# A change to a kernel

A Trainium2 kernel in raw Bass. Each change is traced through the code before it is run; then its result is given, and at the end why.

## The inputs

The reference program's inputs, by name, type and shape:

~~~text
x: float32 [64, 32, 128]
ctx_2048: float32 [64, 257, 256]
L0_xattn_w_qkv: float32 [384, 128]
L0_xattn_w_proj: float32 [128, 128]
L0_xattn_b_proj: float32 [128]
L0_attn_time_maa_x: float32 [1, 1, 128]
L0_attn_time_maa_w: float32 [1, 1, 128]
L0_attn_time_maa_k: float32 [1, 1, 128]
L0_attn_time_maa_v: float32 [1, 1, 128]
L0_attn_time_maa_r: float32 [1, 1, 128]
L0_attn_time_maa_g: float32 [1, 1, 128]
L0_attn_time_maa_w1: float32 [128, 160]
L0_attn_time_maa_w2: float32 [5, 32, 128]
L0_attn_time_decay: float32 [1, 1, 128]
L0_attn_time_decay_w1: float32 [128, 64]
L0_attn_time_decay_w2: float32 [64, 128]
L0_attn_time_faaaa: float32 [16, 8]
L0_attn_W_r: float32 [128, 128]
L0_attn_W_k: float32 [128, 128]
L0_attn_W_v: float32 [128, 128]
L0_attn_W_g: float32 [128, 128]
L0_attn_W_o: float32 [128, 128]
L0_attn_ln_w: float32 [128]
L0_attn_ln_b: float32 [128]
L0_ffn_gate_w: float32 [128, 8]
L0_ffn_Wg: float32 [8, 128, 352]
L0_ffn_Wu: float32 [8, 128, 352]
L0_ffn_Wd: float32 [8, 352, 128]
L0_ffn_Sg: float32 [128, 176]
L0_ffn_Su: float32 [128, 176]
L0_ffn_Sd: float32 [176, 128]
~~~

## The kernel

This version passes the check below. Parts that the changes do not touch are left out, as marked.

~~~python
from contextlib import ExitStack
import concourse.bass as bass
from concourse import mybir
F32 = mybir.dt.float32
F32R = mybir.dt.float32r
ALU = mybir.AluOpType
ACT = mybir.ActivationFunctionType
AX = mybir.AxisListType
BF16 = mybir.dt.bfloat16
I32 = mybir.dt.int32
P = 128
C = 128
B = 64
N = 32
NT = B * N // P
BLK = 512
NB = B * N // BLK
TPB = BLK // P
SPB = BLK // N
# ... lines 20 to 28 left out
TM = 32
TD = 64
E = 8
# ... lines 32 to 47 left out
def perceiver_layer(nc, t, out):
# ... lines 49 to 51 left out
    with ExitStack() as whole:
        def sem(name):
            return whole.enter_context(nc.semaphore(name))
        def sb(name, shape, scope=whole):
            return scope.enter_context(nc.sbuf_tensor(name, shape, F32))
        psum = whole.enter_context(nc.psum_tensor("psum", [P, 8, BLK], F32))
        bank = [psum[:, i, :] for i in range(8)]
# ... lines 59 to 71 left out
        same_head = sb("same_head", [P, P])
# ... lines 73 to 76 left out
        mix_w2_last = sb("mix_w2_last", [TD + TM, C])[TD:TD + TM, :]
        decay_w1 = sb("decay_w1", [P, TD])
        decay_w2 = sb("decay_w2", [TD, C])
        w_time = sb("w_time", [P, 5, C])
# ... lines 81 to 102 left out
        def ln_vector(v, which, x_ready=None):
            at = NB * which
            def centre(n):
# ... lines 106 to 109 left out
                v.wait_ge(s_ln_sum, at + n + 1)
                nc.vector.tensor_scalar(ln_negmean[:, tiles], ln_sum[:, tiles], -1.0 / C, None, ALU.mult).then_inc(s_ln_negmean, 1)
                v.wait_ge(s_ln_negmean, at + n + 1)
# ... lines 113 to 115 left out
            def variance(n):
                tiles = slice(TPB * n, TPB * n + TPB)
                v.wait_ge(s_ln_sq, at + n + 1)
                nc.vector.tensor_reduce(ln_sqsum[:, tiles], x_sq[:, tiles, :], AX.X, ALU.add).then_inc(s_ln_sqsum, 1)
                v.wait_ge(s_ln_sqsum, at + n + 1)
                nc.vector.tensor_scalar(ln_var[:, tiles], ln_sqsum[:, tiles], 1.0 / C, LN_EPS,
                                        ALU.mult, ALU.add).then_inc(s_ln_var, 1)
            def normalise_rows(n):
                tiles = slice(TPB * n, TPB * n + TPB)
                v.wait_ge(s_ln_rstd, at + n + 1)
                nc.vector.tensor_tensor(x_cen[:, tiles, :], x_cen[:, tiles, :],
                                        ln_rstd[:, tiles].unsqueeze(2).broadcast_to([P, TPB, C]),
                                        ALU.mult).then_inc(s_ln_norm, 1)
            centre(0)
            for n in range(NB):
                if n + 1 < NB:
                    centre(n + 1)
                variance(n)
# ... lines 134 to 141 left out
        def ln_scalar_evacuate(act, which, banks, blocks):
            for n in blocks:
                act.wait_ge(s_ln_turned, NB * which + n + 1)
                nc.scalar.copy(ln_T[:, BLK * n:BLK * n + BLK], bank[banks[n % 2]][:]).then_inc(s_ln_T, 1)
# ... lines 146 to 159 left out
        with ExitStack() as scope:
# ... lines 161 to 182 left out
            pT = sb("pT", [P, 2, 2, BLK], scope)
            pT_own = sb("pT_own", [P, 2, BLK], scope)
# ... lines 185 to 234 left out
            def own_rows(n, q):
                r = q % 2
                return v_own_pairs[64 * r:64 * r + N, SPB // 2 * n + q // 2:SPB // 2 * (n + 1):2, :]
# ... lines 238 to 260 left out
            def _(sp):
# ... lines 262 to 289 left out
                sp.dma_start(decay_w1[:], t["L0_attn_time_decay_w1"]).then_inc(s_time_w_in, 16)
                sp.dma_start(decay_w2[:], t["L0_attn_time_decay_w2"]).then_inc(s_time_w_in, 16)
                for k, name in enumerate(["W_r", "W_k", "W_v", "W_g", "W_o"]):
                    sp.dma_start(w_time[:, k, :], t["L0_attn_" + name]).then_inc(s_time_w_in, 16)
                for k, name in enumerate(["time_maa_x", "time_maa_w", "time_maa_k", "time_maa_v", "time_maa_r",
# ... lines 295 to 300 left out
                def expert_weights(turn):
                    if turn == 1:
                        sp.dma_start(w_gate[:], t["L0_ffn_Wg"].rearrange("e h i -> h e i")).then_inc(s_ffn_w_in, 16)
                    elif turn == 2:
                        sp.dma_start(w_up[:], t["L0_ffn_Wu"].rearrange("e h i -> h e i")).then_inc(s_ffn_w_in, 16)
                    elif turn == 3:
                        for k, (start, size) in enumerate(expert_chunks(I)):
                            sp.dma_start(w_down[:].rearrange("p (e k c) -> p e k c", e=E, c=C)[0:size, :, k, :],
                                         t["L0_ffn_Wd"][:, start:start + size, :].rearrange("e i c -> i e c")).then_inc(s_ffn_w_in, 16)
                    else:
# ... lines 311 to 313 left out
                        for k, (start, size) in enumerate(expert_chunks(IS)):
# ... lines 315 to 330 left out
            def _(pool):
# ... lines 332 to 359 left out
                g.tensor_copy(same_head[:].rearrange("p (h d) -> p h d", h=H),
# ... lines 361 to 363 left out
                def ready_q(b, par):
                    n = b // SPB if isinstance(b, int) else None
# ... lines 366 to 370 left out
                    g.tensor_tensor(q_heads[:, par], qT[:, queries_of(b)].unsqueeze(1).broadcast_to([P, HG, N]),
                                    head_in_group_scaled[:].unsqueeze(2).broadcast_to([P, HG, N]), ALU.mult)
                    g.tensor_copy(kT[:, par, NCTX - 1:KEYS], k_own[:, bass.ds(b, 1), :].rearrange("p a n -> p (a n)")).then_inc(s_ready_q, 1)
                def ready_v(b, u):
# ... lines 375 to 380 left out
                    g.tensor_tensor(v_now[:, u // 2], v_own[:, bass.ds(b * (C // 2), C)].unsqueeze(1).broadcast_to([P, 2, C]),
                                    own_row[:].unsqueeze(2).broadcast_to([P, 2, C]), ALU.mult).then_inc(s_ready_v, 2)
                def spread(b, par):
# ... lines 384 to 386 left out
                    g.tensor_tensor(inv_spread[:, par].rearrange("p (g h d) -> p g h d", g=G, h=HG),
                                    quad_of[:].unsqueeze(1).unsqueeze(3).broadcast_to([P, G, HG, D]),
                                    inv_sum[:, par].unsqueeze(2).unsqueeze(3).broadcast_to([P, G, HG, D]),
                                    ALU.mult).then_inc(s_spread, 1)
                def normalise(b, par):
                    pool.wait_ge(s_o_rows, b + 1)
                    g.tensor_tensor(o_masked[:], o_rows[:, par, 0:P].rearrange("p (h n) -> p h n", h=HG),
                                    head_in_group[:].unsqueeze(2).broadcast_to([P, HG, N]), ALU.mult).then_inc(s_o_steps, 1)
# ... lines 395 to 400 left out
                    g.tensor_tensor(attn_T[:, queries_of(b)], o_sum[:], o_rows[:, par, P:P + N], ALU.mult).then_inc(s_attn, 1)
# ... lines 402 to 422 left out
            def _(act):
                def projected(n):
                    act.wait_ge(s_proj, 3 * n + 1)
                    nc.scalar.copy(qT[:, BLK * n:BLK * n + BLK], bank[2][:]).then_inc(s_qT, 1)
                    act.wait_ge(s_proj, 3 * n + 2)
                    nc.scalar.copy(k_own[:, SPB * n:SPB * n + SPB, 0:N],
# ... lines 429 to 486 left out
            def _(pe):
# ... lines 488 to 493 left out
                def project(n):
                    cols = slice(BLK * n, BLK * n + BLK)
# ... lines 496 to 507 left out
                    for k in range(TPB):
                        last = pe.matmul(bank[4 + n % 2][:, C * k:C * k + C], ln_T[:, BLK * n + P * k:BLK * n + P * k + P],
# ... lines 510 to 513 left out
                for n in range(NB):
                    project(n)
                def keys(b, u):
# ... lines 517 to 534 left out
                def values(b, u, par):
# ... lines 536 to 543 left out
                    for c in range(KC):
                        for gr in range(G):
                            rows = slice(N * gr, N * gr + N)
                            pe.matmul(O_OUT[rows, :], v_in[:, u, c, rows],
                                      pT[:, par, gr // 2, P * (2 * (gr % 2) + c):P * (2 * (gr % 2) + c) + P],
                                      start=(c == 0), stop=False, skip_group_check=True)
                    for gr in range(G):
                        rows = slice(N * gr, N * gr + N)
                        pe.matmul(O_OUT[rows, :], v_now[0:OWN_ROWS, u // 2, par, rows],
# ... lines 553 to 556 left out
                keys(0, 0)
                keys(1, 1)
                pe.wait_ge(s_masks_dve, 2)
                def step(b, u):
                    par = u % 2
                    if exists(b):
# ... lines 563 to 569 left out
                        for gr in range(G):
                            rows = slice(N * gr, N * gr + N)
                            last = pe.matmul(bank[S_BANK[gr]][:, 0:KEYS],
                                             q_heads[rows, par].rearrange("p h n -> p (h n)"),
                                             kT[rows, par, :], start=True, stop=True)
                        last.then_inc(s_scores, 1)
                    if exists(b - 1):
# ... lines 577 to 581 left out
                        elif b == 1:
# ... lines 583 to 585 left out
                    if exists(b + 2):
                        keys(b + 2, (u + 2) % NSLOT)
# ... lines 588 to 597 left out
                for n in range(NB):
# ... lines 599 to 601 left out
                    for k in range(TPB):
                        last = pe.matmul(bank[n % 2][:, C * k:C * k + C], attn_T[:, BLK * n + P * k:BLK * n + P * k + P],
# ... lines 604 to 606 left out
            def _(v):
# ... lines 608 to 611 left out
                nc.vector.tensor_scalar(head_in_group_scaled[:], head_in_group[:], float(D) ** -0.5, None,
                                        ALU.mult).then_inc(s_masks_dve, 1)
# ... lines 614 to 616 left out
                nc.vector.tensor_scalar(same_head_mean[:], same_head[:], 1.0 / D, None, ALU.mult).then_inc(s_masks_dve, 1)
# ... lines 618 to 638 left out
                        if not first(b, 3):
                            v.wait_ge(s_pv, b - 2)
                        nc.vector.tensor_copy(pT[:, 1 - par, 1, :], bank[PT_BANK[1]]).then_inc(s_pT1_out, 1)
                        v.wait_ge(s_own_T, b)
                        nc.vector.tensor_copy(pT_own[0:OWN_ROWS, 1 - par, :], OWN_BANK[0:OWN_ROWS, :]).then_inc(s_own_out, 1)
                over_sequences(v, step)
                for n in range(NB):
                    v.wait_ge(s_proj_out, n + 1)
                    tiles = slice(TPB * n, TPB * n + TPB)
                    nc.vector.tensor_tensor(x_sq[:, tiles, :], bank[n % 2][:].rearrange("p (t c) -> p t c", c=C),
                                            b_rows[:].unsqueeze(1).broadcast_to([P, TPB, C]), ALU.add).then_inc(s_proj_bias, 1)
                    v.wait_ge(s_proj_bias, n + 1)
                    nc.vector.tensor_tensor(x_res[:, tiles, :], x_res[:, tiles, :], x_sq[:, tiles, :], ALU.add).then_inc(s_x1, 1)
        w_split = {(name, part): whole.enter_context(nc.sbuf_tensor(f"{name}_{part}", shape, F32R))
                   for name, shape in (("gate", [P, E, I]), ("up", [P, E, I]), ("shared_gate", [P, IS]), ("shared_up", [P, IS]))
                   for part in ("high", "low")}
        s_w_high = sem("s_w_high")
        s_w_low = sem("s_w_low")
        def weight_parts(name, e):
            routed, shared = {"gate": (w_gate, ws_gate), "up": (w_up, ws_up)}[name]
            if e < E:
                return routed[:, e, :], w_split[name, "high"][:, e, :], w_split[name, "low"][:, e, :]
            return shared[:], w_split["shared_" + name, "high"][:], w_split["shared_" + name, "low"][:]
        splits = [(name, e) for e in range(E + 1) for name in ("gate", "up")]
# ... lines 663 to 669 stand in the diff
            diff = tile("diff", [P, 2, BLK])
            mixed_x = tile("mixed_x", [P, BLK])
            mix_hidden = tile("mix_hidden", [P, BLK])
# ... lines 673 to 685 stand in the diff
            y_norm, y_affine, y_gated, decay_exp = [x_cen[:, TPB * k:TPB * k + TPB, :].rearrange("p t c -> p (t c)")
                                                    for k in range(4)]
            names = """s_params_turned s_params s_centre s_diff s_mixed_x s_hidden s_hidden_out
                s_mix s_mix_out s_mixed s_dhidden s_dexp s_decay
                s_recep s_key s_value s_gate s_decayed s_pair s_part s_y
                s_y_cen s_y_sq s_var s_y_log s_y_rstd s_y_norm s_y_affine s_y_gated s_out s_x2""".split()
            (s_params_turned, s_params, s_centre, s_diff, s_mixed_x, s_hidden, s_hidden_out,
# ... lines 693 to 739 stand in the diff
                g = nc.gpsimd
                ln_gpsimd(pool, 1)
                g.memset(gn_eps[:], GN_EPS)
                g.tensor_tensor(centre[:], ident[:], same_head_mean[:], ALU.subtract).then_inc(s_centre, 1)
# ... lines 744 to 775 stand in the diff
                        if n:
                            pool.wait_ge(s_out, n)
                        g.tensor_tensor(y_gated[:], y_affine[:], gate[:, par], ALU.mult).then_inc(s_y_gated, 1)
            @block.scalar
            def _(act):
                ln_scalar_square(act, 1, range(NB - 1))
                ln_scalar_evacuate(act, 1, (0, 1), [0])
                ln_scalar_square(act, 1, [NB - 1])
                ln_scalar_evacuate(act, 1, (0, 1), range(1, NB))
                act.wait_ge(s_params_turned, 1)
                nc.scalar.copy(params[:], bank[2][:, 0:NPAR]).then_inc(s_params, 1)
                for s in order:
                    n = s[1]
                    par = n % 2
                    if s[0] == "hidden":
                        act.wait_ge(s_hidden, n + 1)
                        if n:
                            act.wait_ge(s_mix, 5 * n)
# ... lines 794 to 801 stand in the diff
                        elif s[2] == "r":
                            if n >= 2:
                                act.wait_ge(s_pair, lag_no(n - 1, 0))
                            nc.scalar.copy(recep[:, par], source).then_inc(s_recep, 1)
                        elif s[2] == "k":
                            if n >= 2:
                                act.wait_ge(s_pair, lag_no(n - 1, 0))
                            nc.scalar.copy(key[:, par], source).then_inc(s_key, 1)
                        elif s[2] == "v":
                            if n >= 2:
                                act.wait_ge(s_part, lag_no(n - 1, 0))
                            nc.scalar.copy(value[:, par], source).then_inc(s_value, 1)
                        elif s[2] == "decay2":
                            nc.scalar.activation(decay_exp[:], source, ACT.Exp,
# ... lines 816 to 830 stand in the diff
                        if n:
                            act.wait_ge(s_y_norm, n)
                        nc.scalar.copy(y_cen[:], Y).then_inc(s_y_cen, 1)
                        if n:
                            act.wait_ge(s_var, n)
                        nc.scalar.activation(y_sq[:], Y, ACT.Square).then_inc(s_y_sq, 1)
                    elif s[0] == "variance":
                        act.wait_ge(s_var, n + 1)
                        act.wait_ge(s_centre, 1)
                        if n:
                            act.wait_ge(s_y_norm, n)
                        nc.scalar.activation(y_rstd[:], POST, ACT.Ln, bias=gn_eps[:]).then_inc(s_y_log, 1)
                        act.wait_ge(s_y_log, n + 1)
                        nc.scalar.activation(y_rstd[:], y_rstd[:], ACT.Exp, scale=-0.5).then_inc(s_y_rstd, 1)
                    elif s[0] == "norm":
                        act.wait_ge(s_y_norm, n + 1)
                        if n:
                            act.wait_ge(s_y_gated, n)
                        nc.scalar.activation(y_affine[:], y_norm[:], ACT.Identity, scale=params[:, PAR_LN_W:PAR_LN_W + 1],
                                             bias=params[:, PAR_LN_B:PAR_LN_B + 1]).then_inc(s_y_affine, 1)
            @block.tensor
            def _(pe):
# ... lines 853 to 871 stand in the diff
                    if s[0] == "hidden":
                        pe.wait_ge(s_mixed_x, n + 1)
                        if n == 0:
# ... lines 875 to 881 stand in the diff
                        f = s[2]
                        m = mix_no(n, f)
                        pe.wait_ge(s_hidden_out, n + 1)
                        if m >= 2:
                            pe.wait_ge(s_mix_out, m - 1)
                        rows = slice(TM * f, TM * f + TM)
# ... lines 888 to 910 stand in the diff
                            pe.wait_ge(s_centre, 1)
                            if n:
                                pe.wait_ge(s_y_sq, n)
                        pe.wait_ge(s_part, lag_no(n, lag) + 1)
                        pe.matmul(Y.rearrange(SEQ, n=N)[:, :, lag:N], centre[:],
                                  part[:, lag_no(n, lag) % RING, 0:SPB * (N - lag)].rearrange(SEQ, n=N - lag),
                                  start=(lag == 0), stop=(lag == N - 1)).then_inc(s_y, 1)
                    elif s[0] == "variance":
                        pe.wait_ge(s_y_sq, n + 1)
                        if n:
                            pe.wait_ge(s_x2, n)
                        pe.matmul(POST, same_head_mean[:], y_sq[:], start=True, stop=True).then_inc(s_var, 1)
                    elif s[0] == "output":
                        pe.wait_ge(s_y_log, n + 1)
                        pe.wait_ge(s_y_gated, n + 1)
                        for k in range(TPB):
                            last = pe.matmul(POST[:, C * k:C * k + C], y_gated[:, P * k:P * k + P], w_time[:, W_O, :],
                                             start=True, stop=True)
                        last.then_inc(s_out, 1)
            @block.vector
            def _(v):
                ln_vector(v, 1)
                v.wait_ge(s_params, 1)
                for s in order:
                    n = s[1]
                    par = n % 2
                    cols = slice(BLK * n, BLK * n + BLK)
                    if s[0] == "shift":
                        v.wait_ge(s_ln_T, NB + n + 1)
                        x = ln_T[:, cols].rearrange(SEQ, n=N)
                        dx = diff[:, par].rearrange(SEQ, n=N)
                        if n >= 2:
                            v.wait_ge(s_mix_out, 5 * (n - 1))
                        nc.vector.tensor_tensor(dx[:, :, 1:N], x[:, :, 0:N - 1], x[:, :, 1:N], ALU.subtract)
                        nc.vector.tensor_scalar(dx[:, :, 0:1], x[:, :, 0:1], -1.0, None, ALU.mult).then_inc(s_diff, 1)
                        v.wait_ge(s_diff, n + 1)
                        if n:
# ... lines 948 to 954 stand in the diff
                        v.wait_ge(s_mix, m + 1)
                        if m >= 2:
                            v.wait_ge(s_mixed, m - 1)
                        nc.vector.scalar_tensor_tensor(mix_part[:, m % 2, :], bank[MIX[m % 2]], params[:, k:k + 1],
                                                       diff[:, par], ALU.add, ALU.mult).then_inc(s_mix_out, 1)
                    elif s[0] == "pair":
                        lag = s[2]
                        if lag == 0:
# ... lines 963 to 990 stand in the diff
                        v.wait_ge(s_y_rstd, n + 1)
# ... lines 992 to 998 stand in the diff
                                                POST.rearrange("p (t c) -> p t c", c=C), ALU.add).then_inc(s_x2, 1)
        w_flat = {key: w[:].rearrange("p e i -> p (e i)") for key, w in w_split.items() if key[0] in ("gate", "up")}
        x_rows = nc.dram_tensor("x_rows", (TOKENS, C), F32, kind="Internal").ap()
        y_rows = nc.dram_tensor("y_rows", (P + TOP * TOKENS + NTILE * SLOTS, C), F32, kind="Internal").ap()
        x_rows_tiles = x_rows.rearrange("(t p) c -> p t c", p=P)
        y_rows_tiles = y_rows[P:P + TOP * TOKENS, :].rearrange("(m t p) c -> p m t c", p=P, m=TOP)
        with ExitStack() as scope:
            def tile(name, shape, dtype=F32):
                return scope.enter_context(nc.sbuf_tensor(name, shape, dtype))
            NTK = TOP * NT
            CHUNK = 8
            NCHUNK = NTK // CHUNK
            NXS = 11
            NYS = 12
            GROUP = 8
            PIECES = expert_chunks(IS)
            DOWN = expert_chunks(I)
            rank = tile("rank", [P, E])
            segment = tile("segment", [P, E, NT])
            ahead = tile("ahead", [P, P], BF16)
            all_ones = tile("all_ones", [P, P], BF16)
            row_no = tile("row_no", [P, P], BF16)
            tile_no = tile("tile_no", [P, NTILE], BF16)
            tile_no_e = tile("tile_no_e", [1, NTILE, E])
# ... lines 1023 to 1060 left out
            sh_silu = tile("sh_silu", [P, 2, BLK])
            sh_up = tile("sh_up", [P, 2, BLK])
            sh_hidden = tile("sh_hidden", [P, NB, len(PIECES), BLK])
# ... lines 1064 to 1068 left out
            y_in = [w[:].rearrange("p e i -> p (e i)")[:, BLK * TOP * k:BLK * TOP * (k + 1)]
                    .rearrange("p (m t c) -> p m t c", m=TOP, t=TPB) for w in (w_gate, w_up) for k in range(2)]
            rest = 2 * TOP * BLK
# ... lines 1072 to 1137 left out
            def _(pool):
# ... lines 1139 to 1143 left out
                def low_part(n):
                    cols = slice(BLK * n, BLK * n + BLK)
                    pool.wait_ge(s_ln_T, 2 * NB + n + 1)
                    pool.wait_ge(s_x_high, n + 1)
                    g.tensor_tensor(x_low[:, cols], ln_T[:, cols], x_high[:, cols].bitcast(F32), ALU.subtract).then_inc(s_x_low, 1)
                def shared_hidden(n):
                    for k, (start, size) in enumerate(PIECES):
# ... lines 1151 to 1153 left out
                        g.tensor_tensor(sh_hidden[0:size, n, k, :], sh_silu[0:size, q % 2, :], sh_up[0:size, q % 2, :],
                                        ALU.mult).then_inc(s_sh_hidden, 1)
                def token_part(c):
                    k = slice(CHUNK * c, CHUNK * c + CHUNK)
                    pool.wait_ge(s_tile_hot, c + 1)
                    g.tensor_tensor(tile_token[:, k, :], tile_hot[:, k, :],
                                    token_tile_no[:, k].unsqueeze(2).broadcast_to([P, CHUNK, NTILE]),
                                    ALU.mult).then_inc(s_tile_token, 1)
# ... lines 1162 to 1190 left out
                def gather(i):
                    slot = i % NXS
                    if i >= NXS:
                        pool.wait_ge(s_xs_turned, i - NXS + 1)
                    g.indirect_dma_start(xs[:, slot, :], None, x_rows,
                                         bass.IndirectOffsetOnAxis(ap=source_row[:, i:i + 1].bitcast(mybir.dt.uint32),
                                                                   axis=0)).then_inc(s_xs[slot], 16)
                def scatter(i):
                    slot = i % NYS
                    pool.wait_ge(s_ex_out, i + 1)
                    g.indirect_dma_start(y_rows, bass.IndirectOffsetOnAxis(ap=dest_row[:, i:i + 1].bitcast(mybir.dt.uint32), axis=0),
                                         ys[:, slot, :], None).then_inc(s_ys[slot], 16)
# ... lines 1203 to 1213 left out
            def _(act):
                def evacuate(n):
                    cols = slice(BLK * n, BLK * n + BLK)
# ... lines 1217 to 1219 left out
                def shared_parts(n):
                    for k, (start, size) in enumerate(PIECES):
# ... lines 1222 to 1273 left out
            def _(pe):
                pe.wait_ge(s_ffn_w_in, 16 * FFN_W_DMAS)
                pe.wait_ge(s_w_high, len(splits))
                pe.wait_ge(s_w_low, len(splits))
# ... lines 1278 to 1284 left out
                def shared_product(out, name, start, size, n):
                    _, high, low = weight_parts(name, E)
                    cols = slice(BLK * n, BLK * n + BLK)
                    pe.matmul(out, high[:, start:start + size], x_high[:, cols], start=True, stop=False)
                    pe.matmul(out, high[:, start:start + size], x_low[:, cols], start=False, stop=False)
                    return pe.matmul(out, low[:, start:start + size], x_high[:, cols], start=False, stop=True)
                def shared_up(n):
                    pe.wait_ge(s_x_low, n + 1)
                    for k, (start, size) in enumerate(PIECES):
# ... lines 1294 to 1300 left out
                def shared_down(n):
                    pe.wait_ge(s_sh_hidden, len(PIECES) * (n + 1))
                    for k in range(TPB):
                        for c, (start, size) in enumerate(PIECES):
# ... lines 1305 to 1345 left out
                def owners(first):
                    return nc.values_load_multi_w_load_instructions(
                        tile_owner[0:1, first:min(first + GROUP, NTILE)], engines=(mybir.EngineType.PE,), min_val=0, max_val=E - 1,
                        skip_runtime_bounds_check_because="a sum of at most E - 1 ones, clamped")[1]
# ... lines 1350 to 1357 left out
                def expert_product(out, name, i, col):
                    cols = bass.ds(col, I)
                    pe.matmul(out, xs_high[:, i % 2, :], w_flat[name, "high"][:, cols], start=True, stop=False)
                    pe.matmul(out, xs_high[:, i % 2, :], w_flat[name, "low"][:, cols], start=False, stop=False)
                    return pe.matmul(out, xs_low[:, i % 2, :], w_flat[name, "high"][:, cols], start=False, stop=True)
# ... lines 1363 to 1370 left out
                def turn_hidden(i):
# ... lines 1372 to 1374 left out
                    for c, (start, size) in enumerate(DOWN):
                        last = pe.transpose(HT_BANK[0:size, P * c:P * c + P], ex_hidden[:, i % 2, start:start + size], ident[:])
                    last.then_inc(s_ex_turned, 1)
                def expert_down(i, col):
# ... lines 1379 to 1381 left out
                    for c, (start, size) in enumerate(DOWN):
# ... lines 1383 to 1402 left out
            def _(v):
# ... lines 1404 to 1416 left out
                step(nc.vector.tensor_tensor(is_best[:], is_best[:], ranks, ALU.mult))
                step(nc.vector.tensor_reduce(best_rank[:], is_best[:], AX.X, ALU.max))
                step(nc.vector.tensor_tensor(hot[:, 0], is_best[:], over_experts(best_rank), ALU.is_equal))
                step(nc.vector.scalar_tensor_tensor(others[:], hot[:, 0], -3e38, LOGITS, ALU.mult, ALU.add))
                step(nc.vector.tensor_reduce(second[:], others[:], AX.X, ALU.max))
                step(nc.vector.tensor_tensor(is_second[:], others[:], over_experts(second), ALU.is_equal))
                step(nc.vector.tensor_tensor(is_second[:], is_second[:], ranks, ALU.mult))
# ... lines 1424 to 1426 left out
                step(nc.vector.tensor_tensor(gap[:], second[:], best[:], ALU.subtract))
                assert done[0] == TOP_GAP
                v.wait_ge(s_counts, 1)
                step(nc.vector.tensor_tensor_scan(reach[:].rearrange("p e t -> p (e t)"), segment[:].rearrange("p e t -> p (e t)"),
                                                  TOTAL, 0.0, ALU.mult, ALU.add))
                step(nc.vector.tensor_scalar(padded[:], reach[:, :, NT - 1], float(SLOTS - 1), None, ALU.add))
                step(nc.vector.tensor_scalar(tiles_of[:], padded[:], 7, None, ALU.arith_shift_right))
                step(nc.vector.tensor_tensor_scan(tiles_end[:], segment[:, 0, 1:1 + E], tiles_of[:], 0.0, ALU.mult, ALU.add))
                step(nc.vector.tensor_tensor(base[:], tiles_end[:], tiles_of[:], ALU.subtract))
                step(nc.vector.scalar_tensor_tensor(place[:], base[:].unsqueeze(1).broadcast_to([P, NT, E]), float(SLOTS),
                                                    reach[:].rearrange("p e t -> p t e"), ALU.mult, ALU.add))
                step(nc.vector.tensor_tensor(place[:], place[:], BEFORE, ALU.add))
                step(nc.vector.tensor_tensor(chosen[:], hot[:], place[:].unsqueeze(1).broadcast_to([P, TOP, NT, E]), ALU.mult))
# ... lines 1440 to 1461 left out
                step(nc.vector.scalar_tensor_tensor(spare_dest[:], INVERSE, 0.0, spare_row[:], ALU.is_equal, ALU.mult))
                step(nc.vector.tensor_tensor(dest_row[:], spare_dest[:], INVERSE, ALU.add))
                assert done[0] == TOP_DEST
                def low_part(i):
# ... lines 1466 to 1468 left out
                    nc.vector.tensor_tensor(xs_low[:, i % 2, :], bank[XT_BANK[i % 2]][:, 0:P], xs_high[:, i % 2, :].bitcast(F32),
                                            ALU.subtract).then_inc(s_xs_low, 1)
                def hidden(i):
# ... lines 1472 to 1475 left out
                    nc.vector.tensor_tensor(ex_hidden[:, i % 2, :], ex_silu[:, i % 2, :], bank[U_BANK[i % 2]][:, 0:I],
                                            ALU.mult).then_inc(s_ex_hidden, 1)
# ... lines 1478 to 1483 left out
                for i in range(NTILE + 2):
                    if i + 1 < NTILE:
                        low_part(i + 1)
                    if i < NTILE:
                        hidden(i)
# ... lines 1489 to 1493 left out
                step(nc.vector.tensor_tensor(prob[:, 1], gap_exp[:], prob[:, 0], ALU.mult))
                assert done[0] == TOP_PROB
                for n in range(NB):
                    rows = x_res[:, TPB * n:TPB * n + TPB, :]
                    v.wait_ge(s_sh_down, n + 1)
                    nc.vector.tensor_tensor(rows, bank[SH_DOWN[n]].rearrange("p (t c) -> p t c", c=C), rows,
                                            ALU.add).then_inc(s_sh_added, 1)
                v.wait_ge(s_sh_added, NB)
                for n in range(NB):
                    v.wait_ge(s_x_in[n], 16 + 16 * TOP)
                    for k in range(TPB):
                        row = x_res[:, TPB * n + k, :]
                        last = nc.vector.scalar_tensor_tensor(row, y_in[n][:, 0, k, :], prob[:, 0, TPB * n + k:TPB * n + k + 1],
                                                              row, ALU.mult, ALU.add)
                    last.then_inc(s_y_first, 1)
                    v.wait_ge(s_y_first, n + 1)
                    for k in range(TPB):
                        row = x_res[:, TPB * n + k, :]
                        last = nc.vector.scalar_tensor_tensor(row, y_in[n][:, 1, k, :], prob[:, 1, TPB * n + k:TPB * n + k + 1],
                                                              row, ALU.mult, ALU.add)
# ... lines 1514 to 1521 left out
def kernel(**inputs):
# ... lines 1523 to 1528 left out
    for name in _INS:
        a = _np.ascontiguousarray(inputs[name])
        arrays[f"in_{name}"] = a
        handles[name] = nc.dram_tensor(f"in_{name}", a.shape, _mybir.dt.from_np(a.dtype), kind="ExternalInput").ap()
    out = nc.dram_tensor("out_0", (B, N, C), F32, kind="ExternalOutput").ap()
# ... lines 1534 to 1536 left out
~~~

## The check

Each version is built for the chip and then run in the instruction-level simulator with its race detector on. The run must end, and the outputs must be finite and agree with the reference within bounds. A version can fail by a data race, a semaphore race, a deadlock, NaN or inf, wrong values, a read of memory that it has not written, or a refusal by the build. The simulator fills memory that was never written with NaN and refuses most reads of bytes that still belong to an earlier tile.

## Change 1, to the kernel above

~~~diff
--- before.py
+++ after.py
@@ -663,7 +663,8 @@
         with ExitStack() as scope:
             def tile(name, shape):
                 return sb(name, shape, scope)
-            RING = 3
+            RING = 4
+            AHEAD = 2
             params = tile("params", [P, NPAR])
             gn_eps = tile("gn_eps", [P, 1])
             centre = tile("centre", [P, C])
@@ -673,13 +674,13 @@
             small_hidden = tile("small_hidden", [TD + TM, BLK])
             decay_hidden, mix_hidden_last = small_hidden[0:TD, :], small_hidden[TD:TD + TM, :]
             mix_part = tile("mix_part", [P, 2, BLK])
-            mixed = tile("mixed", [P, 2, 5, BLK])
+            mixed = tile("mixed", [P, 5, BLK])
             decay = tile("decay", [P, 2, BLK])
             recep = tile("recep", [P, 2, BLK])
             key = tile("key", [P, 2, BLK])
             gate = tile("gate", [P, 2, BLK])
             value = tile("value", [P, 2, BLK])
-            decayed = tile("decayed", [P, RING, BLK])
+            decayed = tile("decayed", [P, 2, BLK])
             pair = tile("pair", [P, RING, BLK])
             part = tile("part", [P, RING, BLK])
             y_cen, y_sq, y_rstd = [x_sq[:, TPB * k:TPB * k + TPB, :].rearrange("p t c -> p (t c)") for k in range(3)]
@@ -693,47 +694,57 @@
              s_mix, s_mix_out, s_mixed, s_dhidden, s_dexp, s_decay,
              s_recep, s_key, s_value, s_gate, s_decayed, s_pair, s_part, s_y,
              s_y_cen, s_y_sq, s_var, s_y_log, s_y_rstd, s_y_norm, s_y_affine, s_y_gated, s_out, s_x2) = [sem(n) for n in names]
-            s_prod = sem("s_prod")
+            s_project = sem("s_project")
+            s_sum = sem("s_sum")
             HIDDEN, HIDDEN_LAST, MIX = bank[0], bank[1], (2, 3)
-            PROD, Y, POST = (4, 5), bank[6], bank[7]
-            SEQ, WITHIN = "p (s n) -> p s n", N
-            MIX_ORDER = (1, 3, 2, 0, 4)
+            PROJECT, SUM, Y, POST = (0, 1), (4, 5), bank[6], bank[7]
+            SEQ = "p (s n) -> p s n"
+            MIX_ORDER = (0, 3, 1, 2, 4)
+            PROJECT_ORDER = ("decay1", "r", "k", "decay2", "v", "g")
+            READ_BY = ("decay1", "k", "v", "r", "g")
+            LAGS = N * NB
             def mix_no(n, f):
                 return 5 * n + MIX_ORDER.index(f)
-            def mixing(n):
-                return [("hidden", n)] + [("mix", n, f) for f in MIX_ORDER]
+            def project_no(n, k):
+                return 6 * n + PROJECT_ORDER.index(k)
+            def project_bank(n, k):
+                return bank[PROJECT[project_no(n, k) % 2]]
             def lag_no(n, lag):
                 return N * n + lag
-            order = [("shift", 0)] + mixing(0)
-            for n in range(NB):
-                order += [("project", n, "r"), ("project", n, "k")]
-                if n:
-                    order += [("part", n - 1, N - 1), ("y", n - 1, N - 2)]
-                order += [("project", n, "v"), ("pair", n, 0)]
-                if n:
-                    order += [("y", n - 1, N - 1), ("centre", n - 1)]
-                order += [("project", n, "decay1"), ("pair", n, 1), ("part", n, 0), ("project", n, "decay2"), ("project", n, "g")]
-                for lag in range(2, N):
-                    order += [("pair", n, lag), ("part", n, lag - 1), ("y", n, lag - 2)]
-                    if n:
-                        order += [(name, n - 1) for name, when in (("variance", 2), ("norm", 4), ("gated", 5), ("output", 7))
-                                  if lag == when]
-                    if n + 1 < NB:
-                        if lag == 3:
-                            order.append(("shift", n + 1))
-                        if lag in (5, 7, 8, 10, 11, 13):
-                            order.append(mixing(n + 1)[(5, 7, 8, 10, 11, 13).index(lag)])
-            order += [("part", NB - 1, N - 1), ("y", NB - 1, N - 2), ("y", NB - 1, N - 1)]
-            order += [(name, NB - 1) for name in ("centre", "variance", "norm", "gated", "output")]
-            split_at = {("pair", q // 5, 3 * (q % 5) + 1): q for q in range(len(splits))}
-            prod_no = {}
-            for s in order:
-                if s[0] == "project":
-                    prod_no[(s[2], s[1])] = len(prod_no)
-                elif s[0] == "pair":
-                    prod_no[s] = len(prod_no)
-            def prod_bank(key_):
-                return bank[PROD[prod_no[key_] % 2]]
+            def decayed_no(n, lag):
+                return (N - 2) * n + lag - 2
+            order = [("shift", 0), ("hidden", 0)]
+            for f in MIX_ORDER:
+                order += [("mix", 0, f), ("mix_part", 0, f), ("mixed", 0, f)]
+                if f == 3:
+                    order.append(("project", 0, "decay1"))
+                if f == 1:
+                    order += [("project", 0, "r"), ("project", 0, "k")]
+                if f == 2:
+                    order += [("project", 0, "decay2"), ("project", 0, "v")]
+            order.append(("project", 0, "g"))
+            mix_slot = {6 + k: f for k, f in enumerate(MIX_ORDER)}
+            project_slot = {10: ("decay1",), 11: ("r",), 12: ("k", "decay2"), 13: ("v",), 14: ("g",)}
+            for step in range(-AHEAD, LAGS + N):
+                n, slot = step // N, step % N
+                for kind, at in (("sum", step), ("y", step - 3), ("pair", step + AHEAD), ("part", step - 1), ("decayed", step + AHEAD + 1)):
+                    if 0 <= at < LAGS and (kind != "decayed" or at % N >= 2):
+                        order.append((kind, at // N, at % N))
+                if n >= 1:
+                    order += [(kind, n - 1) for kind, when in (("centre", 2), ("variance", 4), ("norm", 5), ("gated", 7), ("output", 9),
+                                                               ("residual", 10)) if slot == when]
+                if step >= 0 and step % 3 == 2 and step // 3 < len(splits):
+                    order.append(("split", step // 3))
+                if step >= 0 and n + 1 < NB:
+                    if slot == 2:
+                        order.append(("shift", n + 1))
+                    if slot == 4:
+                        order.append(("hidden", n + 1))
+                    if slot in mix_slot:
+                        order.append(("mix", n + 1, mix_slot[slot]))
+                    if slot - 1 in mix_slot:
+                        order += [("mix_part", n + 1, mix_slot[slot - 1]), ("mixed", n + 1, mix_slot[slot - 1])]
+                    order += [("project", n + 1, k) for k in project_slot.get(slot, ())]
             block = scope.enter_context(nc.Block())
             @block.gpsimd
             def _(pool):
@@ -744,32 +755,18 @@
                 for s in order:
                     n = s[1]
                     par = n % 2
-                    if s[0] == "mix":
+                    if s[0] == "mixed":
                         f = s[2]
                         m = mix_no(n, f)
                         pool.wait_ge(s_mix_out, m + 1)
-                        if n >= 2:
-                            pool.wait_ge(s_prod, prod_no[("pair", n - 2, N - 1)] + 1)
-                        g.tensor_tensor(mixed[:, par, f, :], mix_part[:, m % 2, :],
+                        if n:
+                            pool.wait_ge(s_project, project_no(n - 1, READ_BY[f]) + 1)
+                        g.tensor_tensor(mixed[:, f, :], mix_part[:, m % 2, :],
                                         ln_T[:, BLK * n:BLK * n + BLK], ALU.add).then_inc(s_mixed, 1)
-                    elif s[0] == "pair":
-                        lag = s[2]
-                        if lag >= 2:
-                            if lag == 2:
-                                pool.wait_ge(s_recep, n + 1)
-                                pool.wait_ge(s_decay, n + 1)
-                            else:
-                                pool.wait_ge(s_decayed, (N - 2) * n + lag - 2)
-                            if n or lag - RING >= 2:
-                                pool.wait_ge(s_pair, lag_no(n, max(lag - RING + 1, 0)))
-                            before = recep[:, par] if lag == 2 else decayed[:, (lag - 1) % RING]
-                            g.tensor_tensor(decayed[:, lag % RING].rearrange(SEQ, n=N)[:, :, lag:N],
-                                            before.rearrange(SEQ, n=N)[:, :, lag:N],
-                                            decay[:, par].rearrange(SEQ, n=N)[:, :, 1:N - lag + 1], ALU.mult).then_inc(s_decayed, 1)
-                        if s in split_at:
-                            pool.wait_ge(s_w_high, split_at[s] + 1)
-                            exact, high, low = weight_parts(*splits[split_at[s]])
-                            g.tensor_tensor(low, exact, high.bitcast(F32), ALU.subtract).then_inc(s_w_low, 1)
+                    elif s[0] == "split":
+                        pool.wait_ge(s_w_high, s[1] + 1)
+                        exact, high, low = weight_parts(*splits[s[1]])
+                        g.tensor_tensor(low, exact, high.bitcast(F32), ALU.subtract).then_inc(s_w_low, 1)
                     elif s[0] == "gated":
                         pool.wait_ge(s_y_affine, n + 1)
                         pool.wait_ge(s_gate, n + 1)
@@ -794,8 +791,8 @@
                         nc.scalar.activation(mix_hidden[:], HIDDEN[:], ACT.Tanh)
                         nc.scalar.activation(mix_hidden_last, HIDDEN_LAST[0:TM, :], ACT.Tanh).then_inc(s_hidden_out, 1)
                     elif s[0] == "project":
-                        act.wait_ge(s_prod, prod_no[(s[2], n)] + 1)
-                        source = prod_bank((s[2], n))
+                        act.wait_ge(s_project, project_no(n, s[2]) + 1)
+                        source = project_bank(n, s[2])
                         if s[2] == "decay1":
                             act.wait_ge(s_params, 1)
                             nc.scalar.activation(decay_hidden, source[0:TD, :], ACT.Tanh).then_inc(s_dhidden, 1)
@@ -816,15 +813,15 @@
                                                  bias=params[:, PAR_DECAY:PAR_DECAY + 1]).then_inc(s_dexp, 1)
                             act.wait_ge(s_dexp, n + 1)
                             if n >= 2:
-                                act.wait_ge(s_decayed, (N - 2) * (n - 1))
+                                act.wait_ge(s_decayed, decayed_no(n - 1, 2))
                             nc.scalar.activation(decay[:, par], decay_exp[:], ACT.Exp, scale=-1.0).then_inc(s_decay, 1)
                         else:
                             if n >= 2:
                                 act.wait_ge(s_y_gated, n - 1)
                             nc.scalar.activation(gate[:, par], source, ACT.Silu).then_inc(s_gate, 1)
-                    elif s in split_at:
+                    elif s[0] == "split":
                         act.wait_ge(s_ffn_w_in, 16 * FFN_W_DMAS)
-                        exact, high, low = weight_parts(*splits[split_at[s]])
+                        exact, high, low = weight_parts(*splits[s[1]])
                         nc.scalar.copy(high, exact).then_inc(s_w_high, 1)
                     elif s[0] == "centre":
                         act.wait_ge(s_y, lag_no(n + 1, 0))
@@ -853,19 +850,6 @@
                 pe.wait_ge(s_time_w_in, 16 * TIME_W_DMAS)
                 pe.transpose(bank[2][:, 0:NPAR], param_rows[:], ident[0:NPAR, 0:NPAR]).then_inc(s_params_turned, 1)
                 ln_tensor(pe, 1, (0, 1))
-                def freed_by(key_):
-                    n = key_[1]
-                    return {"decay1": (s_dhidden, n + 1), "decay2": (s_dexp, n + 1), "r": (s_recep, n + 1),
-                            "k": (s_key, n + 1), "v": (s_value, n + 1), "g": (s_gate, n + 1),
-                            "pair": (s_part, lag_no(n, key_[-1]) + 1)}[key_[0]]
-                by_no = {no: key_ for key_, no in prod_no.items()}
-                def bank_free(key_):
-                    no = prod_no[key_]
-                    if no >= 2:
-                        pe.wait_ge(*freed_by(by_no[no - 2]))
-                def product(key_, lhsT, rhs, rows=P):
-                    bank_free(key_)
-                    pe.matmul(prod_bank(key_)[0:rows, :], lhsT, rhs, start=True, stop=True).then_inc(s_prod, 1)
                 for s in order:
                     n = s[1]
                     par = n % 2
@@ -875,7 +859,8 @@
                             pe.wait_ge(s_ln_T, 2 * NB)
                             pe.wait_ge(s_params, 1)
                         else:
-                            pe.wait_ge(s_hidden_out, n)
+                            pe.wait_ge(s_value, n)
+                            pe.wait_ge(s_gate, n)
                         pe.matmul(HIDDEN, mix_w1[:, 0:4 * TM], mixed_x[:], start=True, stop=True)
                         pe.matmul(HIDDEN_LAST[0:TM, :], mix_w1[:, 4 * TM:5 * TM], mixed_x[:], start=True, stop=True).then_inc(s_hidden, 1)
                     elif s[0] == "mix":
@@ -888,23 +873,37 @@
                         w2, hid = (mix_w2[rows, :], mix_hidden[rows, :]) if f < 4 else (mix_w2_last, mix_hidden_last)
                         pe.matmul(bank[MIX[m % 2]], w2, hid, start=True, stop=True).then_inc(s_mix, 1)
                     elif s[0] == "project":
+                        if s[2] in ("decay1", "r"):
+                            pe.wait_ge(s_mix, 5 * n + 1)
+                            pe.wait_ge(s_hidden_out, n + 1)
+                        elif s[2] == "k":
+                            pe.wait_ge(s_dhidden, n + 1)
+                        elif s[2] == "decay2":
+                            pe.wait_ge(s_recep, n + 1)
+                        elif s[2] == "v":
+                            pe.wait_ge(s_key, n + 1)
+                        else:
+                            pe.wait_ge(s_dexp, n + 1)
+                        out_ = project_bank(n, s[2])
                         if s[2] == "decay1":
                             pe.wait_ge(s_mixed, mix_no(n, 0) + 1)
-                            product(("decay1", n), decay_w1[:], mixed[:, par, 0, :], TD)
+                            pe.matmul(out_[0:TD, :], decay_w1[:], mixed[:, 0, :], start=True, stop=True).then_inc(s_project, 1)
                         elif s[2] == "decay2":
                             pe.wait_ge(s_dhidden, n + 1)
-                            product(("decay2", n), decay_w2[:], decay_hidden)
+                            pe.matmul(out_, decay_w2[:], decay_hidden, start=True, stop=True).then_inc(s_project, 1)
                         else:
                             w, f = {"r": (W_R, 3), "k": (W_K, 1), "v": (W_V, 2), "g": (W_G, 4)}[s[2]]
                             pe.wait_ge(s_mixed, mix_no(n, f) + 1)
-                            product((s[2], n), w_time[:, w, :], mixed[:, par, f, :])
-                    elif s[0] == "pair":
+                            pe.matmul(out_, w_time[:, w, :], mixed[:, f, :], start=True, stop=True).then_inc(s_project, 1)
+                    elif s[0] == "sum":
                         lag = s[2]
-                        pe.wait_ge(s_pair, lag_no(n, lag) + 1)
-                        bank_free(s)
+                        q = lag_no(n, lag)
+                        pe.wait_ge(s_pair, q + 1)
+                        if q >= 2:
+                            pe.wait_ge(s_part, q - 1)
                         some = SPB * (N - lag)
-                        pe.matmul(prod_bank(s)[:, 0:some], same_head[:], pair[:, lag_no(n, lag) % RING, 0:some],
-                                  start=True, stop=True).then_inc(s_prod, 1)
+                        pe.matmul(bank[SUM[q % 2]][:, 0:some], same_head[:], pair[:, q % RING, 0:some],
+                                  start=True, stop=True).then_inc(s_sum, 1)
                     elif s[0] == "y":
                         lag = s[2]
                         if lag == 0:
@@ -948,7 +947,7 @@
                             v.wait_ge(s_hidden, n)
                         nc.vector.scalar_tensor_tensor(mixed_x[:], diff[:, par], params[:, PAR_X:PAR_X + 1],
                                                        ln_T[:, cols], ALU.mult, ALU.add).then_inc(s_mixed_x, 1)
-                    elif s[0] == "mix":
+                    elif s[0] == "mix_part":
                         f = s[2]
                         k = (PAR_W, PAR_K, PAR_V, PAR_R, PAR_G)[f]
                         m = mix_no(n, f)
@@ -963,28 +962,41 @@
                             v.wait_ge(s_recep, n + 1)
                             v.wait_ge(s_key, n + 1)
                         elif lag >= 2:
-                            v.wait_ge(s_decayed, (N - 2) * n + lag - 1)
+                            v.wait_ge(s_decayed, decayed_no(n, lag) + 1)
                         q = lag_no(n, lag)
                         if q >= RING:
-                            v.wait_ge(s_prod, prod_no[("pair", (q - RING) // N, (q - RING) % N)] + 1)
-                        out_ = pair[:, q % RING, 0:SPB * (N - lag)].rearrange(SEQ, n=N - lag)
-                        keys = key[:, par].rearrange(SEQ, n=N)[:, :, 0:N - lag]
+                            v.wait_ge(s_sum, q - RING + 1)
                         if lag == 0:
                             nc.vector.scalar_tensor_tensor(pair[:, q % RING], recep[:, par], params[:, PAR_BONUS:PAR_BONUS + 1],
                                                            key[:, par], ALU.mult, ALU.mult).then_inc(s_pair, 1)
                         else:
-                            reached = recep[:, par] if lag == 1 else decayed[:, lag % RING]
-                            nc.vector.tensor_tensor(out_, reached.rearrange(SEQ, n=N)[:, :, lag:N], keys, ALU.mult).then_inc(s_pair, 1)
+                            near = recep[:, par] if lag == 1 else decayed[:, lag % 2]
+                            nc.vector.tensor_tensor(pair[:, q % RING, 0:SPB * (N - lag)].rearrange(SEQ, n=N - lag),
+                                                    near.rearrange(SEQ, n=N)[:, :, lag:N],
+                                                    key[:, par].rearrange(SEQ, n=N)[:, :, 0:N - lag], ALU.mult).then_inc(s_pair, 1)
+                    elif s[0] == "decayed":
+                        lag = s[2]
+                        if lag == 2:
+                            v.wait_ge(s_recep, n + 1)
+                            v.wait_ge(s_decay, n + 1)
+                        else:
+                            v.wait_ge(s_decayed, decayed_no(n, lag))
+                        near = recep[:, par] if lag == 2 else decayed[:, (lag - 1) % 2]
+                        nc.vector.tensor_tensor(decayed[:, lag % 2].rearrange(SEQ, n=N)[:, :, lag:N],
+                                                near.rearrange(SEQ, n=N)[:, :, lag:N],
+                                                decay[:, par].rearrange(SEQ, n=N)[:, :, 1:N - lag + 1],
+                                                ALU.mult).then_inc(s_decayed, 1)
                     elif s[0] == "part":
                         lag = s[2]
                         q = lag_no(n, lag)
-                        v.wait_ge(s_prod, prod_no[("pair", n, lag)] + 1)
-                        v.wait_ge(s_value, n + 1)
+                        v.wait_ge(s_sum, q + 1)
+                        if lag == 0:
+                            v.wait_ge(s_value, n + 1)
                         if q >= RING:
                             v.wait_ge(s_y, q - RING + 1)
                         some = SPB * (N - lag)
                         nc.vector.tensor_tensor(part[:, q % RING, 0:some].rearrange(SEQ, n=N - lag),
-                                                prod_bank(("pair", n, lag))[:, 0:some].rearrange(SEQ, n=N - lag),
+                                                bank[SUM[q % 2]][:, 0:some].rearrange(SEQ, n=N - lag),
                                                 value[:, par].rearrange(SEQ, n=N)[:, :, 0:N - lag], ALU.mult).then_inc(s_part, 1)
                     elif s[0] == "norm":
                         v.wait_ge(s_y_cen, n + 1)
@@ -992,7 +1004,7 @@
                         if n:
                             v.wait_ge(s_y_affine, n)
                         nc.vector.tensor_tensor(y_norm[:], y_cen[:], y_rstd[:], ALU.mult).then_inc(s_y_norm, 1)
-                    elif s[0] == "output":
+                    elif s[0] == "residual":
                         v.wait_ge(s_out, n + 1)
                         tiles = slice(TPB * n, TPB * n + TPB)
                         nc.vector.tensor_tensor(x_res[:, tiles, :], x_res[:, tiles, :],
~~~

### Trace

1. Hunks in order.
   - RING goes from 3 to 4 and AHEAD = 2 is new.
   - `mixed` loses its parity dimension and `decayed` has 2 slots. `pair` and `part` follow RING.
   - `s_prod` becomes `s_project` and `s_sum`. Projections use banks 0 and 1, sums use 4 and 5. MIX_ORDER, the numbering helpers and `order` are rewritten, with new kinds "mix_part", "mixed", "sum", "decayed", "split" and "residual".
   - Pool: "mixed" and "split" replace "mix" and the split part of "pair". The decayed product leaves Pool.
   - Scalar: project waits, the decay wait and "split" are renumbered.
   - Tensor: `bank_free` and `product` go. Hidden, project and sum get explicit waits.
   - Vector: "mix_part", "pair", "decayed", "part" and "residual".

2. Space. `mixed` drops 5*2048 bytes and `decayed` drops 2048; `pair` and `part` gain 2048 each. The net is 8192 bytes less per partition. One more semaphore is taken; the total is not printed.

3. Event ranges, LAGS = 128, N = 32, NB = 4.
   - Step -2 gives pair 0; step -1 gives pair 1 and decayed 2; step 0 gives sum 0, pair 2, decayed 3; step 1 gives sum 1, pair 3, part 0, decayed 4.
   - Step 29 gives pair 31, and decayed at 32 is skipped since 32 % 32 < 2. Step 31 gives pair (1,1) and decayed (1,2).
   - The last y (127) is at step 130, and centre 3 comes in that step after it. Residual 3 is at step 138, inside the range ending at 159.
   - Splits come at steps 2, 5, ..., 53, which is 18 of them, matching `len(splits)`.

4. Is the sum chain free of a cycle? At step s the Vector queue holds pair s+2, part s-1, decayed s+3.
   - Pair s+2 waits `v.wait_ge(s_sum, q - RING + 1)`, so sum s-2, issued two steps back.
   - Part s-1 waits `s_sum` at s, so sum s-1. It also waits `s_y` for y(s-5), issued at step s-2.
   - Sum s waits for pair s (Vector step s-2) and, by `pe.wait_ge(s_part, q - 1)`, part s-2 (step s-1). Y s-3 waits for part s-3.
   - Every wait points to an earlier step, or, within a step, to an event earlier in `order`.

5. Ring slots and sum banks. Pair q overwrites slot q % 4 after sum q-4 has read it; part q does so after y q-4. Sum q writes bank 4 + q % 2 after part q-2 has read that bank. Each count has one producer, so the increments are in order, and no bank is accessed by two engines at once.

6. Can two `decayed` slots suffice? Decayed(lag) overwrites slot lag % 2, holding decayed(lag-2). Its readers are decayed(lag-1) and pair(lag-2).
   - Decayed(lag-1) has completed: `v.wait_ge(s_decayed, decayed_no(n, lag))`. For lag 3 of n = 0 this is 1.
   - Pair(lag-2) is issued at step lag-4, before decayed(lag-1) in that step. The Trainium skill's tensor engine page calls the Vector engine strict FIFO, and its Vector page says the next op does not start until the pipe empties, save for ops that are not held. Beyond that, the wait is on decayed(lag-1), an instruction queued after pair(lag-2), so the read is behind a completed successor.
   - Crossing n: decayed(1,2) at step 31 writes slot 0. Pair(0,31) at step 29 waited for decayed(0,31), the last reader of slot 0, and pair(0,30) was queued ahead of that one.
   - Reads after writes are covered: pair waits `decayed_no(n, lag) + 1`, and 30 events per n match (N - 2)*n.

7. Recep, key, value, decay and gate have two parities.
   - At n = 2 recep and key wait for `s_pair` at 32, all of n = 0. Decayed(0,2) also reads recep, but pair(0,2) waited for it.
   - Value waits `s_part` at 32. Decay waits `decayed_no(1, 2)` = 30, all of n = 0. Gate waits for gated(0), at step 39, while project g of n = 2 is at step 46.
   - Dropping the value wait for lag > 0 leaves lag 0's wait earlier on the same queue, with the value still held.

8. Banks 0 and 1 now carry both hidden and projections. Projection numbers modulo 2 give decay1, k, v bank 0 and r, decay2, g bank 1.
   - Decay1 and r wait `s_hidden_out` n+1, after both Tanh reads.
   - k waits `s_dhidden`, decay2 `s_recep`, v `s_key`, g `s_dexp`: each is the Scalar read of the same bank's previous product.
   - Hidden n waits `s_value` n and `s_gate` n, the last readers of both banks. At n = 0 it waits `s_ln_T` at 2*NB, so layer norm has emptied them.
   - Decay2 contracts 64 rows where its neighbours contract 128, but r is evacuated before it and decay2 before g, so no two of them write the bank together.

9. Does a single `mixed` get overwritten early? Pool waits `project_no(n - 1, READ_BY[f]) + 1`. READ_BY is decay1, k, v, r, g for f = 0..4, and PE uses decay1 = 0, r = 3, k = 1, v = 2, g = 4, so each entry names the true reader. `s_mixed` counts in MIX_ORDER, as does `order`, so `mix_no(n, f) + 1` is right.

10. `decay_hidden` is rewritten by Tanh of n after `s_project` 6n+1, which implies decay2 of n-1 (6(n-1)+4) completed. `mix_hidden` is guarded by the printed `act.wait_ge(s_mix, 5 * n)`.

11. Prologue, in-order queues. PE: hidden, mix 0 and mix 1, decay1 (mixed count 1), mix 2 (waits `s_mix_out` 1), r, k (mixed counts 2 and 3), mix 3, decay2, v (mixed count 4), mix 4, g. Scalar follows in the same sequence, and Pool and Vector need only mixes already issued. No engine waits on something behind itself.

12. Steady state. Slot 4: PE variance precedes hidden; Scalar also does variance first. Slot 6 mix, slot 7 mix_part and mixed, slot 10 decay1, then r, k with decay2, v, g. Gated (slot 7) precedes output (9) and residual (10). Splits need only finished weight loads on Scalar, then `s_w_high` on Pool. The four chains advance in order.

13. Y and POST. Y(n,0), at step 32n+3, waits `s_y_sq` n from centre n-1, listed one step earlier. Output still waits `s_y_log`; variance waits `s_x2`, now raised by "residual" after `s_out`. The values computed at each lag use the same slices as before.

14. The forecast is a pass. The riskiest new access is decayed(lag) overwriting a slot that pair(lag-2) read on the same engine; it closes with `v.wait_ge(s_decayed, decayed_no(n, lag))` on an instruction queued after that read. Remaining doubt lies in the builder's semaphore total and the lines left out.

Verdict before the run: it passes the check (chance of passing: 88 in 100).

### Result

The version passed the check.

## Why change 1 passed

A near version read memory that it had not written, or went out of bounds:

~~~text
RuntimeError: Attempt to read data for sbuf tensor shared_up_high (id: 71) accessed memory that's potentially conflicting with
  - attn_T (line 56, 
~~~

From that version to this one:

~~~diff
--- before.py
+++ after.py
@@ -734,5 +734,5 @@
                     order += [(kind, n - 1) for kind, when in (("centre", 2), ("variance", 4), ("norm", 5), ("gated", 7), ("output", 9),
                                                                ("residual", 10)) if slot == when]
-                if step % 3 == 2 and step // 3 < len(splits):
+                if step >= 0 and step % 3 == 2 and step // 3 < len(splits):
                     order.append(("split", step // 3))
                 if step >= 0 and n + 1 < NB:
~~~

The place most easily broken is the new start of the schedule: `for step in range(-AHEAD, LAGS + N)` with `AHEAD = 2` runs steps -2 and -1. In Python -1 % 3 is 2 and -1 // 3 is -1, which is below 18. Without `step >= 0 and`, step -1 therefore appends `("split", -1)`.

`splits[-1]` is `("up", 8)`, whose high part is `shared_up_high`, the tensor the message names. Pool's `pool.wait_ge(s_w_high, s[1] + 1)` then waits for 0, which is already true. Its subtract can read `high` before Scalar's `nc.scalar.copy(high, exact)` has written it, over bytes the message ties to `attn_T`. The blamed engine is likely Pool; the printed message is cut off.

The guard keeps steps 2, 5, ..., 53, which are 18 splits numbered 0 to 17, so the smallest Pool wait is 1, met only by a finished copy. By the code, the unguarded version would also have 19 increments, letting each later wait be met one copy early (the message shown does not report this). The deciding rule is the code's count plus the checker's refusal of reads of bytes that still belong to an earlier tile.

The rest holds by printed waits, such as `v.wait_ge(s_decayed, decayed_no(n, lag))` before a slot is reused.

On a chip. No chip run of this version is shown, and a pass in the simulator leaves that open.

The trace in hindsight. The forecast was right. Step 3 decided this place: its "steps 2, 5, ..., 53, which is 18 of them" recounts correctly, since (53 - 2) / 3 + 1 = 18. It did not quote the `step >= 0` guard or try the split condition at step -1, and step 14 named the `decayed` slots as the riskiest access instead, which close by the semaphore as step 6 said. Step 12 gave the Scalar-to-Pool order of a split without its counts.

The result settles the doubt over the semaphore total in step 2 and, for this check, the left-out lines. No step rested on a guess about them.

To carry over. When a schedule loop is made to start at a negative step, evaluate each modulo, floor division and list index at the negative values, and check that no event with index -1 turns a wait for index + 1 into a wait for 0.
